# A change to a kernel

A Trainium2 kernel in raw Bass. Each change is traced through the code before it is run; then its result is given, and at the end why.

## The inputs

From the reference program:

~~~python
kernel_name = 'mk_hybrid_d1_jaxref_r4_e774d6'
~~~

The reference program's inputs, by name, type and shape:

~~~text
L0_attn_a_x: float32 [8, 2048, 256]
L0_attn_a_in_proj_w: float32 [512, 256]
L0_attn_a_sel_proj_w: float32 [2072, 256]
L0_attn_a_out_proj_w: float32 [256, 512]
L0_attn_a_A_log: float32 [8]
L0_attn_a_dt_bias: float32 [8]
L0_attn_a_rms_weight: float32 [512]
L0_attn_b_in_w: float32 [256, 768]
L0_attn_b_in_b: float32 [768]
L0_attn_b_short_w: float32 [768, 3]
L0_attn_b_short_b: float32 [768]
L0_attn_b_mlp_w1: float32 [3, 64]
L0_attn_b_mlp_b1: float32 [64]
L0_attn_b_mlp_w2: float32 [64, 64]
L0_attn_b_mlp_b2: float32 [64]
L0_attn_b_mlp_w3: float32 [64, 64]
L0_attn_b_mlp_b3: float32 [64]
L0_attn_b_mlp_wo: float32 [64, 256]
L0_attn_b_freq: float32 [1, 64]
L0_attn_b_filt_bias: float32 [256]
L0_attn_b_out_w: float32 [256, 256]
L0_attn_b_out_b: float32 [256]
L0_ffn_W_r: float32 [256, 256]
L0_ffn_W_k: float32 [256, 256]
L0_ffn_W_v: float32 [256, 256]
L0_ffn_mu_r: float32 [256]
L0_ffn_mu_k: float32 [256]
~~~

## The kernel

This version passes the check below. Parts that the changes do not touch are left out, as marked.

~~~python
import numpy as np
import concourse.bass as bass
from concourse import mybir
from collections import namedtuple
from contextlib import ExitStack
F32 = mybir.dt.float32
F32R = mybir.dt.float32r
ALU = mybir.AluOpType
ACT = mybir.ActivationFunctionType
BATCH, SEQ, DIM = 8, 2048, 256
HEADS, HEAD_U, STATE = 8, 64, 128
TOK = 128
CHUNKS = SEQ // TOK
TILES = BATCH * CHUNKS
COLS = TILES * HEADS
KT = DIM // 128
GROUP = 4
# ... lines 18 to 25 stand in the diff
TWO_PI_LO = float(2.0 * np.pi - 6.28125)
SIN_LIMIT = 3.1415925
def wait(eng, sem, value):
    if isinstance(value, int) and value <= 0:
        return
    eng.wait_ge(sem, value)
def over(ap, n):
    return ap.unsqueeze(len(ap.shape)).broadcast_to(list(ap.shape) + [n])
def normalise_tokens(nc, ctx, t):
    sb = lambda name, shape, dt=F32: ctx.enter_context(nc.sbuf_tensor(name, shape, dt))
    ps = lambda name, shape, dt=F32: ctx.enter_context(nc.psum_tensor(name, shape, dt))
    sem = lambda name: ctx.enter_context(nc.semaphore(name))
    w_scal = sb("w_scal", [128, KT, 32])
    R, GROUPS, LAGS, PEELED = 4, TILES // 4, 4, 2
    xg = [sb(f"xg{u}", [128, 4, DIM]) for u in range(R)]
    two = lambda name, shape: [sb(f"{name}{p}", shape) for p in range(2)]
# ... lines 42 to 66 left out
    with nc.Block() as block:
        @block.sync
        def _(sp):
            sp.wait_ge(consts, 1)
            sp.dma_start(w_scal[:, :, 0:24], t["w_scal"].rearrange("(k p) n -> p k n", p=128)).then_inc(w_in, 16)
# ... lines 72 to 99 left out
            g_.tensor_tensor(t["bound"][:, :], t["upto"][:, :], t["ident"][:, :], ALU.subtract)
            pool.drain()
            g_.tensor_scalar(t["bound"][:, :], t["bound"][:, :], BEYOND, None, ALU.mult)
            pool.drain()
            g_.tensor_tensor(t["bound"][:, :], t["bound"][:, :], t["ident"][:, :], ALU.add)
# ... lines 105 to 141 left out
        def _(pe):
# ... lines 143 to 162 left out
            def scalars_over(n, g, v):
# ... lines 164 to 166 left out
                nc.tensor.transpose(p_sc[p][:, :, :].rearrange("p q n -> p (q n)"), scT[p][:, :], t["ident"][:, :]).then_inc(scal_ready, 1)
# ... lines 168 to 173 left out
        def _(act):
# ... lines 175 to 185 left out
            def take_rows(n, g, v):
# ... lines 187 to 189 left out
                nc.scalar.copy(scT[p][:, :], p_scT[p][:, :]).then_inc(rows_taken, 1)
# ... lines 191 to 194 left out
            for p in range(2):
                act.wait_ge(xt_out[p], 16 * GROUPS // 2)
def scan_and_filter(nc, ctx, t):
    sb = lambda name, shape, dt=F32: ctx.enter_context(nc.sbuf_tensor(name, shape, dt))
    sem = lambda name: ctx.enter_context(nc.semaphore(name))
    HALF = SEQ // 2
    params = sb("params_all", [128, TILES, P_ALL])
# ... lines 202 to 208 stand in the diff
    params_flat = params[:, :, :].rearrange("p t n -> p (t n)")
    pos = params_flat[0:3, 0:SEQ]
    w1, w2, w3, wo = sb("mlp_w1", [3, FILT]), sb("mlp_w2", [128, FILT]), sb("mlp_w3", [128, FILT]), sb("mlp_wo", [128, DIM])
    freq_b = sb("freq_b", [128, 4])
    h, r, m = sb("mlp_h", [128, HALF]), sb("mlp_r", [128, HALF]), sb("mlp_m", [128, HALF])
    taps = sb("taps", [128, KT, TOK - 1 + SEQ])
# ... lines 215 to 217 left out
    pp = [ctx.enter_context(nc.psum_tensor(f"p_sp{k}", [128, COLS], F32)) for k in range(3)]
    ph = ctx.enter_context(nc.psum_tensor("p_mlp", [128, HALF], F32))
    names = "small_in weights_in weights_hi weights_done scan_dve scan_act scan_pe layer_out reduced sine taps_out stored".split()
    DT, LOGS, OMD, ANGLES, TURNED, PARAMS = range(1, 7)
    SOFT, EL, EXPS, SINES = range(1, 5)
    CUMULATED, SUMS, ROWS = range(1, 4)
    s = {n: sem("sf_" + n) for n in names}
    as3 = lambda ap: ap.rearrange("p (t h) -> p t h", h=HEADS)
    col = lambda at: params[:, :, at:at + HEADS]
    w_u, w_bc, in_w = t["w_u_sb"], t["w_bc_sb"], t["in_w_sb"]
    LAYERS = ((w1, pos), (w2, h), (w3, h))
    outs = ((ph, 0, 0), (pp[0], 0, 1), (pp[1], 1, 0), (pp[2], 1, 1))
    with nc.Block() as block:
        @block.sync
        def _(sp):
            by_k = lambda name: t[name].rearrange("(k p) n -> p k n", p=128)
            sp.dma_start(dt_bias[:, :], t["dt_bias"].partition_broadcast(128)).then_inc(s["small_in"], 16)
            sp.dma_start(a_neg[:, :], t["A_log"].partition_broadcast(128)).then_inc(s["small_in"], 16)
            sp.dma_start(pos, t["pos"]).then_inc(s["small_in"], 16)
            sp.dma_start(w1[:, :], t["mlp_w1"]).then_inc(s["small_in"], 16)
            for half in range(2):
                rows = slice(half * FILT, (half + 1) * FILT)
                for dst, src in ((w2, "mlp_w2"), (w3, "mlp_w3"), (wo, "mlp_wo"), (freq_b, "freq_b")):
                    sp.dma_start(dst[rows, :], t[src]).then_inc(s["small_in"], 16)
            for dst, src in ((raw_bc, by_k("w_bc")), (raw_u, by_k("w_u")), (raw_in, by_k("in_w")),
# ... lines 243 to 245 left out
                sp.dma_start(dst, src).then_inc(s["weights_in"], 16)
            sp.wait_ge(s["weights_done"], 1)
            for k in range(KT):
                sp.dma_start(taps[:, k, TOK - 1:], t["decay"][k * 128:(k + 1) * 128, :]).then_inc(s["weights_in"], 16)
# ... lines 250 to 259 stand in the diff
            w_out, rms_w, mu, mu_rest = t["w_out_sb"], t["rms_w_sb"], t["mu_sb"], t["mu_rest_sb"]
# ... lines 261 to 267 stand in the diff
            for k in range(4):
                g_.tensor_scalar(w_out[:, k, :], w_out[:, k, :], rms_w[:, k:k + 1], None, ALU.mult)
# ... lines 270 to 277 left out
            for n, (raw, (hi, lo)) in enumerate(((raw_bc, w_bc), (raw_u, w_u), (raw_in, in_w))):
                pool.wait_ge(s["weights_hi"], n + 1)
                for k in range(KT):
# ... lines 281 to 286 stand in the diff
            v_ = nc.vector
            scal = t["scal"]
# ... lines 289 to 309 left out
            v_.scalar_tensor_tensor(out=arr["m"][:, :], in0=arr["dt"][:, :], scalar=-1.0, in1=arr["dt"][:, :],
                                    op0=ALU.mult, op1=ALU.max).then_inc(s["scan_dve"], 1)
            reduce_layer(0)
            dve.wait_ge(s["scan_act"], SOFT)
# ... lines 314 to 318 left out
            v_.reciprocal(arr["m2"][:, :], arr["e2"][:, :])
            v_.tensor_tensor(as3(arr["dth"][:, :]), as3(arr["dt"][:, :]), scal[:, :, 16:24], ALU.mult)
            v_.tensor_tensor(as3(arr["a"][:, :]), as3(arr["dt"][:, :]),
                             a_neg[:, :].unsqueeze(1).broadcast_to([128, TILES, HEADS]), ALU.mult)
# ... lines 323 to 329 stand in the diff
            reduce_layer(1)
            dve.wait_ge(s["scan_pe"], CUMULATED)
            off4 = off.rearrange("p (b c h) -> p b c h", b=BATCH, c=CHUNKS)
# ... lines 333 to 341 left out
            dve.drain().then_inc(s["scan_dve"], 1)
            for shift, dst in ((0.0, turn), (0.25, arr["m"][:, :])):
# ... lines 344 to 354 left out
                if shift:
                    v_.tensor_scalar(dst, dst, 2.0 * np.pi * shift, None, ALU.add)
                    dve.drain()
                v_.tensor_scalar(dst, dst, SIN_LIMIT, -SIN_LIMIT, ALU.min, ALU.max)
# ... lines 359 to 366 stand in the diff
            v_.reciprocal(arr["e1"][:, :], arr["e2"][:, :])
            dve.drain()
            v_.scalar_tensor_tensor(out=col(P_RHO), in0=as3(arr["gam"][:, :]), scalar=TINY, in1=as3(arr["e1"][:, :]), op0=ALU.max, op1=ALU.mult)
            dve.wait_ge(s["scan_act"], SINES)
            pair = params[:, :, P_SIN:P_SIN + 16].rearrange("p t (h s) -> p t h s", s=2)
            v_.tensor_copy(col(P_COS), as3(arr["dt"][:, :]))
# ... lines 373 to 378 stand in the diff
            dve.drain().then_inc(s["scan_dve"], 1)
            reduce_layer(2)
# ... lines 381 to 387 left out
        def _(act):
            s_ = nc.scalar
            act.wait_ge(s["scan_dve"], DT)
# ... lines 391 to 396 left out
            act.drain().then_inc(s["scan_act"], 1)
            act.wait_ge(s["reduced"], 1)
            s_.activation(h[:, :], r[:, :], ACT.Sin).then_inc(s["sine"], 1)
            act.wait_ge(s["weights_in"], 16 * 11)
            for raw, (hi, lo) in ((raw_bc, w_bc), (raw_u, w_u), (raw_in, in_w)):
                s_.copy(hi[:, :, :], raw).then_inc(s["weights_hi"], 1)
            act.wait_ge(s["reduced"], 2)
# ... lines 404 to 416 stand in the diff
            s_.activation(arr["dt"][:, :], arr["m"][:, :], ACT.Sin)
            act.drain().then_inc(s["scan_act"], 1)
            act.wait_ge(s["reduced"], 3)
            s_.activation(h[:, :], r[:, :], ACT.Sin).then_inc(s["sine"], 1)
        @block.tensor
        def _(pe):
            mm = nc.tensor.matmul
            def filter_layer(layer):
                w, src = LAYERS[layer]
# ... lines 426 to 438 left out
            pe.wait_ge(s["scan_dve"], LOGS)
# ... lines 440 to 443 left out
            pe.wait_ge(s["scan_dve"], OMD)
# ... lines 445 to 450 left out
            pe.wait_ge(s["scan_dve"], ANGLES)
            for q in range(2):
                c = slice(q * 512, (q + 1) * 512)
                mm(pp[0][:, c], t["upto"][:, :], arr["a"][:, c], start=True, stop=True)
                mm(pp[1][:, c], t["after"][:, :], arr["a"][:, c], start=True, stop=True)
# ... lines 456 to 463 stand in the diff
            for bank, k, half in outs:
                rows = slice(half * FILT, (half + 1) * FILT)
                for q in range(2):
                    c = slice(q * 512, (q + 1) * 512)
                    last = mm(bank[:, c], wo[rows, k * 128:(k + 1) * 128], h[rows, c], start=True, stop=True)
                last.then_inc(s["layer_out"], 1)
def mixer_and_first_ffn(nc, ctx, t):
# ... lines 471 to 481 stand in the diff
    two = lambda name, shape, dt=F32: [sb(f"{name}{p}", shape, dt) for p in range(2)]
    xnT_raw = two("xnT_raw", [128, KT, TOK])
    xnT = [two(f"xnT{p}", [128, KT, TOK], F32R) for p in range(2)]
    par = two("par", [128, QUAD, P_ALL])
# ... lines 486 to 492 stand in the diff
    y_sq, half_sum, y_sum, ms_eps, y_rstd = sb("y_sq", [128, 512]), sb("half_sum", [128, 256]), sb("y_sum", [128, 128]), sb("ms_eps", [128, 1]), sb("y_rstd", [128, 1])
    x = two("x_quad", [128, QUAD, DIM])
    xn = {n: sb(f"xn_{n}", [128, QUAD, DIM]) for n in (1, 2)}
# ... lines 496 to 499 left out
    k_sq, gate = sb("k_sq", [128, KT, SPAN]), sb("gate", [128, QUAD, DIM])
    x2T = two("x2T", [128, KT, SPAN], F32R)
    conv, vx = sb("conv", [128, 6, SPAN]), sb("vx", [128, KT, SPAN])
    up_last, up_kept, up_before, halo, halo_more = (sb(n, [128, 6, 2]) for n in ("up_last", "up_kept", "up_before", "halo", "halo_more"))
# ... lines 504 to 515 stand in the diff
                               "residual2", "rstd2", "norm2", "x2n_over", "x2_hi", "x2_lo", "load_xnT0", "load_xnT1", "load_el0", "load_el1"), 2)
    PER_QUAD |= dict.fromkeys(BY_GROUP, 2 * QUAD)
    PER_QUAD |= dict.fromkeys(("widen", "took", "taps"), 6)
    def wait_for(eng, step, i):
        if step[:-1] in BY_GROUP:
            step, i = step[:-1], 2 * i + int(step[-1])
        each = 16 if step.startswith(("load", "store")) else 1
        wait(eng, s[step], min(i + 1, PER_QUAD.get(step, QUAD) * QUADS) * each if isinstance(i, int) else (i + 1) * each)
    def wait_loaded(eng, what, w):
        wait(eng, s[f"{what}{w.p}"], 16 * ((w.n - w.p) // 2 + 1) if isinstance(w.n, int) else 8 * (w.n + (2 - w.p)))
# ... lines 526 to 536 left out
    def bank_read(eng, uses, key, n):
        at = [name for name, _, _, _ in uses].index(key)
        if isinstance(n, int):
            for m, (_, reader, each, off) in enumerate(uses):
                wait_for(eng, reader, each * (n - (0 if m < at else 1)) + off)
        else:
            _, reader, each, off = uses[at - 1]
            wait_for(eng, reader, each * n + (off - (0 if at else each)))
    BC = "bc"
    heads = lambda ap: ap.rearrange("p (h n) -> p h n", h=GROUP)
# ... lines 547 to 549 left out
    of_group = lambda at, w, g: par[w.p][:, w.q, at + g * GROUP:at + (g + 1) * GROUP]
# ... lines 551 to 554 left out
            def tile(q, lag, step, *args):
                i = QUAD * n + q - lag
                if 0 <= i < TILES:
                    step(i, Place(i // QUAD, i % QUAD, i // QUAD % 2), *args)
            def quad(lag, step, *args):
                if 0 <= n - lag < QUADS:
                    step(n - lag, (n - lag) % 2, *args)
            body(tile, quad, n)
    with nc.Block() as block:
        @block.sync
        def _(sp):
            at = lambda n: n if isinstance(n, int) else sp.snap(n)
# ... lines 567 to 578 left out
            def load_el(i, w):
                rows_at, freed = at(i * (HEADS * TOK)), at(2 * i - 2)
                wait(sp, s["take_y"], freed)
                src = el_rows[bass.ds(rows_at, HEADS * TOK)]
# ... lines 583 to 585 left out
            def load_par(n, pp):
                par_at, freed = at(n * (QUAD * P_ALL)), at(n * QUAD - QUAD)
                taken = at(n * (2 * QUAD) - 2 * QUAD)
                wait(sp, s["carry_state"], freed)
# ... lines 590 to 595 stand in the diff
                wait(sp, s["store_x2"], stored)
                sp.dma_start(x[pp][:, :, :], rows("x", block_at)).then_inc(s[f"load_x{pp}"], 16)
# ... lines 598 to 601 left out
            def store_conv(n, pp):
                tok_at, done = at(n * SPAN), at(n * 1)
                wait_for(sp, "short_filter", done)
                sp.dma_start(flat["x0T_dram"][:, :, bass.ds(tok_at, SPAN)], conv[:, 0:KT, :]).then_inc(s["store_x0"], 16)
# ... lines 606 to 618 stand in the diff
                        quad(2, store_conv)
            rounds(body)
# ... lines 621 to 623 left out
        def _(pe):
            mm, tp = nc.tensor.matmul, nc.tensor.transpose
            pe.wait_ge(s["setup"], 1)
            def project_bc(i, w, g, c):
                wait_for(pe, "split_rest", i)
                wait_for(pe, f"rotate_{BC[c]}{1 - g}", i - 1 + g)
                for n, (p, q, k) in enumerate(SPLIT):
                    last = mm(p_bc[c][:, :], xnT[w.q % 2][p][:, k, :], w_bc[q][:, k, c * 1024 + g * W4:c * 1024 + (g + 1) * W4],
# ... lines 632 to 641 stand in the diff
                for n, (p, q, k) in enumerate(SPLIT):
                    last = mm(p_gram[:, :], xnT[w.q % 2][p][:, k, :], w_u[q][:, k, :], start=(n == 0), stop=(n == len(SPLIT) - 1))
# ... lines 644 to 650 left out
            def gram(i, w, g):
                wait_for(pe, f"copy_b{g}", i)
                wait_for(pe, f"copy_c{g}", i)
# ... lines 654 to 657 left out
                last.then_inc(s["gram"], 1)
            def outputs(i, w, g):
                wait_for(pe, f"mix{g}", i)
# ... lines 661 to 673 left out
                last.then_inc(s["outputs"], 1)
# ... lines 675 to 689 left out
            def sum_over(j, w, n, q):
                wait_for(pe, "pair_sums", j)
                bank_read(pe, BANK_POST[Y_BANK[q]], f"sum_over{q}", n)
                mm(p_post[Y_BANK[q]][:, 0:1], y_sum[:, :], t["ones"][:, 0:1], start=True, stop=True).then_inc(s["sum_over"], 1)
# ... lines 694 to 727 left out
            def x2n_over(n, pp):
# ... lines 729 to 734 left out
            def widen(n, pp, e):
# ... lines 736 to 792 left out
        def _(act):
            s_ = nc.scalar
# ... lines 795 to 799 left out
            def exponentials(i, w, g):
                wait_for(act, f"logs{g}", i)
                wait_for(act, f"mix{g}", i - 1)
                s_.activation(decay[g][:, :], p_arg[:, :], ACT.Exp).then_inc(s["exp"], 1)
            def own_bounds(i, w, g):
                wait_loaded(act, "load_par", w)
                wait_for(act, f"own{g}", i - 1)
# ... lines 807 to 809 left out
                last.then_inc(s["diagonal"], 1)
            def copy_turned(i, w, g, c):
                wait_for(act, f"over_{BC[c]}{g}", i)
                wait_for(act, f"gram{g}", i - 1)
                if c == 1:
                    wait_for(act, f"outputs{g}", i - 1)
                s_.copy(turned_t[g][c][:, :], p_tr[:, :]).then_inc(s[f"copy_{BC[c]}"], 1)
            def copy_state(i, w):
                wait_for(act, "turn_state", i)
                wait_for(act, "outputs1", i - 1)
                s_.copy(state[1 - w.q % 2][:, :], p_tr[:, :]).then_inc(s["copy_state"], 1)
            def square_y(j, w):
                wait_for(act, "take_y1", j)
                wait_for(act, "pair_sums", j - 1)
                s_.activation(y_sq[:, :], yT[w.q % 2][:, :], ACT.Square, scale=float((HEADS * HEAD_U) ** -0.5)).then_inc(s["square_y"], 1)
            def mean_square(j, w, q):
                wait_for(act, "sum_over", j)
                wait_for(act, "scan_rstd", j - 1)
                s_.activation(ms_eps[:, :], p_post[Y_BANK[q]][:, 0:1], ACT.Identity, bias=rms_eps[:, :]).then_inc(s["mean_sq"], 1)
            def normalised(n, pp, which, half):
                wait_for(act, f"rstd{which}", 2 * n + half)
                wait_for(act, "xn_over" if which == 1 else "x2n_over", 2 * (n - 1) + 1)
                for q in (2 * half, 2 * half + 1):
                    last = s_.activation(xn[which][:, q, :], x[pp][:, q, :], ACT.Identity, scale=rstd[which][:, q:q + 1], bias=shift[which][:, q:q + 1])
                last.then_inc(s[f"norm{which}"], 1)
# ... lines 835 to 843 left out
            def relu_squared(n, pp, e):
                wait_for(act, "key", 2 * n + e)
                wait_for(act, "value", 2 * (n - 1) + 1)
                s_.activation(k_sq[:, e, :], p_post[e][:, :], ACT.Relu).then_inc(s["relu"], 1)
                act.drain()
                s_.activation(k_sq[:, e, :], k_sq[:, e, :], ACT.Square).then_inc(s["key_sq"], 1)
            def tanh(n, pp, h):
                wait_for(act, "receptance", 2 * n + h)
                wait_for(act, "residual2", 2 * (n - 1) + h)
                s_.activation(gate[:, 2 * h:2 * h + 2, :], p_post[1 - h][:, :].rearrange("p (q c) -> p q c", q=2), ACT.Tanh, scale=0.5).then_inc(s["tanh"], 1)
            def x2_hi(n, pp, k):
                wait_for(act, "x2n_over", 2 * n + k)
                wait_for(act, "widen", 6 * (n - 1) + 5)
                s_.copy(x2T[0][:, k, :], p_post[k][:, :]).then_inc(s["x2_hi"], 1)
            def take_up(n, pp, e):
                wait_for(act, "widen", 6 * n + e)
                wait_for(act, "halo", n)
                wait_for(act, "short_filter", n - 1)
                if e < KT:
                    wait_for(act, "store_x0", n - 1)
                column = p_post[W_BANK[e]]
# ... lines 865 to 870 stand in the diff
                    tile(q, 1, exponentials, 1)
                    if q == 1:
                        quad(2, x2_hi, 0)
# ... lines 874 to 914 left out
        def _(pool):
            g_ = nc.gpsimd
            for p in range(2):
                g_.memset(state[p][:, :], 0.0)
                g_.memset(state_p[p][:, :], 0.0)
# ... lines 920 to 937 stand in the diff
                if c == 0:
                    wait_for(pool, "new_state", i - 2)
                g_.tensor_tensor(turned(w, g, c)[:, :], rot1[c][:, :], rot2[c][:, :], ALU.add).then_inc(s[f"turn_{BC[c]}"], 1)
            def decay_values(i, w):
                wait_for(pool, "gate_values", i)
                wait_for(pool, "new_state", i - 1)
                g_.tensor_tensor(all_heads(u_w[:, :]), all_heads(u_g[:, :]), over(param(P_W, w), HEAD_U), ALU.mult).then_inc(s["weigh_values"], 1)
# ... lines 945 to 959 left out
            def layer_rstd(n, pp, which, half):
                wait_for(pool, f"residual{which}", 4 * n + 2 * half + 1 if which == 1 else 2 * n + half)
                wait_for(pool, f"norm{which}", 2 * (n - 1) + half)
# ... lines 963 to 966 left out
                g_.tensor_tensor(shift[which][:, c], minus_mean[which][:, c], rstd[which][:, c], ALU.mult).then_inc(s[f"rstd{which}"], 1)
# ... lines 968 to 975 left out
            def before_filter(n, pp):
                wait_for(pool, "took", 6 * (n - 1) + 5)
                wait_for(pool, "short_filter", n - 1)
# ... lines 979 to 986 left out
                g_.tensor_tensor(halo[:, :, 0], halo[:, :, 0], halo_more[:, :, 0], ALU.add).then_inc(s["halo"], 1)
            split_xnT(0, Place(0, 0, 0))
            def body(tile, quad, n):
# ... lines 990 to 1002 stand in the diff
                    tile(q, 0, add_turned, 1, 0)
                    if q == 0:
# ... lines 1005 to 1013 left out
        def _(dve):
            v_ = nc.vector
            def rotate(i, w, g, c):
# ... lines 1017 to 1019 left out
                wait_loaded(dve, "load_par", w)
# ... lines 1021 to 1023 left out
                v_.tensor_tensor(parts(rot2[c][:, :]), parts(p_bc[c][:, :])[:, :, ::-1, :],
                                 over(sin.rearrange("p (h s) -> p h s", s=2), STATE // 2), ALU.mult).then_inc(s[f"rotate_{BC[c]}"], 1)
            def gate_values(i, w):
# ... lines 1027 to 1029 left out
                v_.tensor_tensor(all_heads(u_g[:, :]), all_heads(p_gram[:, :]), over(param(P_G, w), HEAD_U), ALU.mult).then_inc(s["gate_values"], 1)
            def cut_decay(i, w, g):
                wait_for(dve, f"diagonal{g}", i)
                wait_for(dve, f"exp{g}", i)
                v_.tensor_tensor(decay[g][:, :], decay[g][:, :], own[g][:, :], ALU.min).then_inc(s["own"], 1)
            def weigh_gram(i, w, g):
                wait_for(dve, f"gram{g}", i)
                wait_for(dve, f"own{g}", i)
                wait_for(dve, f"outputs{g}", i - 1)
                v_.tensor_tensor(mix[g][:, :], p_gram[:, :], decay[g][:, :], ALU.mult).then_inc(s["mix"], 1)
            def take_y(i, w, g):
                wait_for(dve, f"outputs{g}", i)
# ... lines 1042 to 1047 left out
                v_.tensor_tensor(yT[w.q % 2][:, g * H64:(g + 1) * H64], p_y[:, 0:H64], y_from[g][:, :], ALU.add).then_inc(s["take_y"], 1)
# ... lines 1049 to 1052 left out
            def moments(which, places, src, by):
# ... lines 1054 to 1060 left out
                v_.tensor_scalar(var_eps[which][:, c], mean_var[which][:, c, 1], LN_EPS, None, ALU.add).then_inc(s[by], 1)
# ... lines 1062 to 1091 left out
            def x2_lo(n, pp, k):
                wait_for(dve, "x2_hi", 2 * n + k)
                v_.tensor_tensor(x2T[1][:, k, :], p_post[k][:, :], x2T[0][:, k, :].bitcast(F32), ALU.subtract).then_inc(s["x2_lo"], 1)
            def taps(n, pp, e):
# ... lines 1096 to 1102 left out
            def short_filter(n, pp):
# ... lines 1104 to 1109 left out
                v_.tensor_tensor(by_tile(vx[:, :, :])[:, :, ::-1], by_tile(conv[:, 4:6, :]), by_tile(conv[:, 2:4, :]), ALU.mult).then_inc(s["short_filter"], 1)
# ... lines 1111 to 1154 left out
def long_convolution(nc, ctx, t):
    sb = lambda name, shape, dt=F32: ctx.enter_context(nc.sbuf_tensor(name, shape, dt))
    sem = lambda name: ctx.enter_context(nc.semaphore(name))
    U, Q, SLOTS = 4, 4, 8
    H, LAGS64 = TOK // 2, 2 * CHUNKS
    PAIRS, QUADS = DIM // 2, DIM // U
    ident = t["ident"]
# ... lines 1162 to 1186 left out
    ROW = TOK - 1 + SEQ
    taps = t["taps_dram"].rearrange("d n -> (d n)")
    with nc.Block() as block:
        @block.sync
        def _(sp):
            flat = {n: t[n].rearrange("c t n -> (c t n)") for n in ("vxT_dram", "x0T_dram", "yT_dram")}
            QUAD = U * TILES * TOK
            rows = lambda name, m: flat[name][m * QUAD:(m + 1) * QUAD].rearrange("(u t n) -> t u n", u=U, t=TILES)
            def fill(n):
                slot = n % SLOTS
                wait(sp, conv_ready, n - SLOTS + 1)
                for c in range(2):
                    src = taps[(2 * n + c) * ROW + H:(2 * n + c + 1) * ROW]
# ... lines 1200 to 1257 left out
        def _(pe):
            mm, tp = nc.tensor.matmul, nc.tensor.transpose
# ... lines 1260 to 1334 left out
def project_and_second_ffn(nc, ctx, t):
    sb = lambda name, shape, dt=F32: ctx.enter_context(nc.sbuf_tensor(name, shape, dt))
    two = lambda name, shape: [sb(f"{name}_{p}", shape) for p in range(2)]
# ... lines 1338 to 1340 left out
    R, SLOTS = 8, 4
    load_in = [ctx.enter_context(nc.semaphore(f"load{u}")) for u in range(SLOTS)]
    stored = [ctx.enter_context(nc.semaphore(f"stored{u}")) for u in range(SLOTS)]
    ident = t["ident"]
# ... lines 1345 to 1352 left out
    x_r, x_k, tanh_r, k_sq = two("x_r3", [128, KT, TOK]), two("x_k3", [128, KT, TOK]), two("tanh3", [128, DIM]), two("k_sq3", [128, KT, TOK])
# ... lines 1354 to 1357 left out
    def wait_for(eng, step, i):
        wait(eng, s[step], i + 1)
    def in_slot(sem, each, g, v, back=0):
        return sem[v % SLOTS], each * (R // SLOTS * g + (v - back) // SLOTS + 1)
    LAGS = 6
# ... lines 1363 to 1375 left out
    with nc.Block() as block:
        @block.sync
        def _(sp):
            at = lambda n: n if isinstance(n, int) else sp.snap(n)
# ... lines 1380 to 1442 left out
        def _(act):
            s_ = nc.scalar
# ... lines 1445 to 1471 left out
        def _(pe):
            mm, tp = nc.tensor.matmul, nc.tensor.transpose
# ... lines 1474 to 1513 left out
        def _(dve):
# ... lines 1515 to 1537 left out
            def output(g, v):
# ... lines 1539 to 1543 left out
                wait(dve, *in_slot(stored, 16, g, v, SLOTS))
                v_.scalar_tensor_tensor(out=out[v % SLOTS][:, :], in0=gated[p][:, :], scalar=0.5, in1=x3[v % R][:, :], op0=ALU.mult, op1=ALU.add).then_inc(s["output2"], 1)
            def body(on):
                on(0, add_and_stats)
                on(2, shift_mix)
                on(4, output)
            rounds(dve, body)
def build(nc, t):
    with ExitStack() as ctx:
        const = lambda name, dt=F32: ctx.enter_context(nc.sbuf_tensor(name, [128, 128], dt))
        for n in ("ident", "upto", "after", "ones", "nxt", "wrap", "bound"):
            t[n] = const(n)
        t["minus_half"] = ctx.enter_context(nc.sbuf_tensor("minus_half", [128, 4], F32))
# ... lines 1557 to 1562 stand in the diff
            t[n] = nc.dram_tensor(n, (DIM, TILES, TOK), F32, kind="Internal").ap()
        keepers = lambda name, shape: ctx.enter_context(nc.sbuf_tensor(name, shape, F32))
        for n in ("w_r", "w_k", "w_v"):
            t[n + "_sb"] = keepers(n + "_sb", [128, KT, DIM])
        t["mu_sb"] = keepers("mu_sb", [128, 2, KT])
        with ExitStack() as mixer:
# ... lines 1569 to 1575 stand in the diff
            with ExitStack() as early:
                t["scal"] = early.enter_context(nc.sbuf_tensor("scal", [128, TILES, 24], F32))
                with ExitStack() as c:
                    normalise_tokens(nc, c, t)
                with ExitStack() as c:
                    scan_and_filter(nc, c, t)
            with ExitStack() as c:
                mixer_and_first_ffn(nc, c, t)
        with ExitStack() as c:
# ... lines 1585 to 1591 stand in the diff
    import concourse.bacc as _bacc
    from concourse import mybir as _mybir
# ... lines 1594 to 1597 left out
    order = (_np.arange(2 * HEADS)[:, None] * STATE
             + _np.concatenate([_np.arange(0, STATE, 2), _np.arange(1, STATE, 2)])[None]).reshape(-1)
    where = _np.linspace(0.0, 1.0, SEQ, dtype=f32)
    turn = (2.0 * _np.pi * _np.linspace(0.0, SEQ - 1.0, SEQ) / SEQ).astype(f32) * f32(1e-4)
# ... lines 1602 to 1614 stand in the diff
        "w_r": a["ffn_W_r"].T, "w_k": a["ffn_W_k"].T, "w_v": a["ffn_W_v"].T,
        "mu": _np.stack([a["ffn_mu_r"].reshape(KT, 128).T, a["ffn_mu_k"].reshape(KT, 128).T], axis=1),
        "in_w": a["b_in_w"], "in_b": a["b_in_b"].reshape(-1, 128).T,
# ... lines 1618 to 1626 left out
~~~

## The check

Each version is built for the chip and then run in the instruction-level simulator with its race detector on. The run must end, and the outputs must be finite and agree with the reference within bounds. A version can fail by a data race, a semaphore race, a deadlock, NaN or inf, wrong values, a read of memory that it has not written, or a refusal by the build. The simulator fills memory that was never written with NaN and refuses most reads of bytes that still belong to an earlier tile. The race detector takes semaphore waits and drains, with what follows from them, as order. Queue order serves between TensorE's matmuls and transposes, except in the row-tile case below; on another engine it does not order a compute instruction's write after an earlier compute instruction's read, whatever the distance. It also counts as data races, when nothing orders them, two engines on one PSUM bank and 32-partition quadrant, reads included; two matmuls from different row tiles of one tiling mode into one bank and quadrant; and two Pool instructions in which different Q7 cores both read or both write the same 16 partitions, the cores being counted from each operand's start partition. A wait on an engine's compute instruction covers its earlier compute instructions. Most reads of SBUF or PSUM bytes last written under another tensor's name are refused, padding included.

## Change 1, to the kernel above

~~~diff
--- before.py
+++ after.py
@@ -18,8 +18,8 @@
 INNER = 3 * DIM
 FILT = 64
 LN_EPS, RMS_EPS = 1e-5, 1e-6
-P_COS, P_SIN, P_A, P_G, P_RHO, P_W, P_EL, P_ET, P_ALL = 0, 8, 24, 40, 48, 56, 64, 72, 76
-P_EARLY = P_G
+P_COS, P_SIN, P_G, P_RHO, P_W, P_EL, P_ET, P_ALL = 0, 8, 24, 32, 40, 48, 56, 60
+PIECES, GRID = 4, 98304.0
 BEYOND, TINY = 1e38, 1e-30
 ROUND = 12582912.0
 TWO_PI_HI = 6.28125
@@ -202,7 +202,8 @@
     arr = {n: sb("sp_" + n, [128, COLS]) for n in ("e1", "e2", "dt", "dth", "gam", "a", "m", "m2")}
     scal_flat = t["scal"][:, :, :].rearrange("p t n -> p (t n)")
     off, ang, turn = (scal_flat[:, k * COLS:(k + 1) * COLS] for k in range(3))
-    a_hi = sb("sp_a_hi", [128, COLS], F32R)
+    cum = [sb(f"sp_cum{p}", [128, COLS]) for p in range(PIECES)]
+    coarse, fine = cum[0], cum[2]
     omd = sb("sp_omd", [128, COLS + HEADS])
     dt_bias, a_neg = sb("dt_bias", [128, HEADS]), sb("a_neg", [128, HEADS])
     el_rows = arr["dth"][:, :].rearrange("p (b n) -> p b n", b=BATCH)
@@ -250,10 +251,12 @@
             sp.wait_ge(s["scan_dve"], PARAMS)
             sp.dma_start(t["params_dram"], params[:, :, :]).then_inc(s["stored"], 16)
             sp.dma_start(t["el_dram"].rearrange("(b p) n -> p b n", p=128), el_rows).then_inc(s["stored"], 16)
+            for p in range(PIECES):
+                sp.dma_start(t["cum_dram"][p].rearrange("(b c) n -> c b n", c=128), cum[p][:, :].rearrange("c (b n) -> c b n", b=BATCH)).then_inc(s["stored"], 16)
             for k in range(KT):
                 sp.wait_ge(s["taps_out"], 2 * k + 2)
                 sp.dma_start(t["taps_dram"][k * 128:(k + 1) * 128, :], taps[:, k, :]).then_inc(s["stored"], 16)
-            sp.wait_ge(s["stored"], 64)
+            sp.wait_ge(s["stored"], 16 * (4 + PIECES))
         @block.gpsimd
         def _(pool):
             g_ = nc.gpsimd
@@ -261,7 +264,6 @@
             short, in_b, all_taps_b, keep = t["short_sb"], t["in_b_sb"], t["all_taps_b_sb"], t["keep_sb"]
             g_.memset(keep[:, :], 1.0)
             g_.memset(t["rms_eps_sb"][:, :], RMS_EPS)
-            g_.tensor_copy(t["after_r"][:, :], t["after"][:, :])
             pool.drain()
             g_.memset(keep[:, :].rearrange("p (b c) -> p b c", b=BATCH)[:, :, 0], 0.0)
             pool.wait_ge(s["weights_in"], 16 * 11)
@@ -281,6 +283,13 @@
                     g_.tensor_tensor(lo[:, k, :], raw[:, k, :], hi[:, k, :].bitcast(F32), ALU.subtract)
             pool.drain()
             g_.memset(taps[:, :, 0:TOK - 1], 0.0)
+            pool.drain().then_inc(s["weights_done"], 1)
+            pool.wait_ge(s["scan_dve"], LOGS)
+            g_.tensor_scalar(coarse[:, :], arr["a"][:, :], GRID, None, ALU.add)
+            pool.drain()
+            g_.tensor_scalar(coarse[:, :], coarse[:, :], GRID, None, ALU.subtract)
+            pool.drain()
+            g_.tensor_tensor(fine[:, :], arr["a"][:, :], coarse[:, :], ALU.subtract)
             pool.drain().then_inc(s["weights_done"], 1)
         @block.vector
         def _(dve):
@@ -323,7 +332,6 @@
             dve.drain().then_inc(s["scan_dve"], 1)
             v_.tensor_tensor(arr["gam"][:, :], arr["m2"][:, :], arr["dt"][:, :], ALU.mult)
             v_.tensor_scalar(arr["m2"][:, :], arr["m2"][:, :], -1.0, 1.0, ALU.mult, ALU.add)
-            v_.tensor_copy(a_hi[:, :], arr["a"][:, :])
             dve.drain()
             v_.tensor_tensor(omd[:, 0:COLS], arr["m2"][:, :], arr["dt"][:, :], ALU.mult)
             dve.drain().then_inc(s["scan_dve"], 1)
@@ -359,8 +367,6 @@
                 dve.drain()
             dve.drain().then_inc(s["scan_dve"], 1)
             dve.wait_ge(s["weights_done"], 1)
-            v_.tensor_copy(col(P_A), as3(a_hi[:, :].bitcast(F32)))
-            v_.tensor_tensor(col(P_A + HEADS), as3(arr["a"][:, :]), as3(a_hi[:, :].bitcast(F32)), ALU.subtract)
             v_.tensor_scalar(arr["e2"][:, :], arr["e1"][:, :], 1e-30, None, ALU.max)
             v_.tensor_copy(col(P_G), as3(arr["e1"][:, :]))
             dve.drain()
@@ -373,6 +379,8 @@
             v_.tensor_copy(pair[:, :, :, 1], as3(off))
             v_.tensor_scalar(pair[:, :, :, 0], as3(off), -1.0, None, ALU.mult)
             dve.wait_ge(s["scan_act"], EXPS)
+            for k in range(2):
+                v_.tensor_tensor(cum[2 * k + 1][:, :].bitcast(F32R), pp[1 + k][:, :], cum[2 * k][:, :], ALU.subtract)
             by_seq = params[:, :, :].rearrange("p (b c) n -> p b c n", b=BATCH)
             v_.memset(by_seq[:, :, 0, P_EL:P_ALL], 0.0)
             v_.memset(el_rows[0:HEADS, :, :], 0.0)
@@ -404,13 +412,16 @@
             s_.activation(h[:, :], r[:, :], ACT.Sin).then_inc(s["sine"], 1)
             act.wait_ge(s["scan_pe"], SUMS)
             act.wait_ge(s["weights_done"], 1)
-            s_.activation(col(P_EL), as3(pp[0][:, :]), ACT.Exp).then_inc(s["scan_act"], 1)
+            s_.activation(col(P_EL), as3(pp[0][:, :]), ACT.Exp)
             s_.activation(col(P_W), as3(pp[1][:, :]), ACT.Exp)
             for e in range(2):
                 rows = slice(e * HEAD_U, (e + 1) * HEAD_U)
                 s_.activation(params[rows, :, P_ET:P_ET + HEADS // 2], as3(pp[2][rows, :])[:, :, e::2], ACT.Exp)
+            act.drain().then_inc(s["scan_act"], 1)
             act.wait_ge(s["scan_pe"], ROWS)
             s_.activation(el_rows, pp[0][:, :].rearrange("p (b n) -> p b n", b=BATCH), ACT.Exp)
+            for k in range(2):
+                s_.copy(cum[2 * k][:, :].bitcast(F32R), pp[1 + k][:, :])
             act.drain().then_inc(s["scan_act"], 1)
             act.wait_ge(s["scan_dve"], TURNED)
             s_.activation(off, turn, ACT.Sin)
@@ -456,8 +467,10 @@
                 last = mm(pp[2][:, c], t["ones"][:, :], arr["a"][:, c], start=True, stop=True)
             last.then_inc(s["scan_pe"], 1)
             pe.wait_ge(s["scan_act"], EL)
-            for b in range(BATCH):
-                last = mm(pp[0][:, b * TOK:(b + 1) * TOK], arr["a"][:, b * 128:(b + 1) * 128], t["upto"][:, :], start=True, stop=True)
+            pe.wait_ge(s["weights_done"], 2)
+            for dst, src in ((pp[0], arr["a"]), (pp[1], coarse), (pp[2], fine)):
+                for b in range(BATCH):
+                    last = mm(dst[:, b * TOK:(b + 1) * TOK], src[:, b * 128:(b + 1) * 128], t["upto"][:, :], start=True, stop=True)
             last.then_inc(s["scan_pe"], 1)
             pe.wait_ge(s["scan_act"], EXPS)
             pe.wait_ge(s["sine"], 3)
@@ -471,11 +484,12 @@
     sb = lambda name, shape, dt=F32: ctx.enter_context(nc.sbuf_tensor(name, shape, dt))
     W4 = GROUP * STATE
     H64 = GROUP * HEAD_U
+    GROUPS = HEADS // GROUP
     QUAD = 4
     QUADS = TILES // QUAD
     SPAN = QUAD * TOK
-    ident, upto, after, bound = t["ident"], t["upto"], t["after"], t["bound"]
-    w_u, w_bc, in_w, after_r = t["w_u_sb"], t["w_bc_sb"], t["in_w_sb"], t["after_r"]
+    ident, bound = t["ident"], t["bound"]
+    w_u, w_bc, in_w = t["w_u_sb"], t["w_bc_sb"], t["in_w_sb"]
     w_out, in_b, short, all_taps_b = t["w_out_sb"], t["in_b_sb"], t["short_sb"], t["all_taps_b_sb"]
     w_r, w_k, w_v, mu, mu_rest = t["w_r_sb"], t["w_k_sb"], t["w_v_sb"], t["mu_sb"], t["mu_rest_sb"]
     keep, rms_eps = t["keep_sb"], t["rms_eps_sb"]
@@ -486,7 +500,8 @@
     rot1, rot2 = two("rot1_", [128, W4]), two("rot2_", [128, W4])
     turned_b, turned_c = [two(f"turned_b{g}", [128, W4]) for g in range(2)], two("turned_c", [128, W4])
     turned_t = [two(f"turned_t{g}", [128, W4]) for g in range(2)]
-    steps = two("steps", [128, W4], F32R)
+    sums_t, sums_s = sb("sums_t", [128, GROUPS, W4], F32R), sb("sums_s", [128, 2 * QUAD, TOK], F32R)
+    ROWS = PIECES * HEADS
     decay, own, mix = two("decay", [128, W4]), two("own", [128, W4]), two("mix", [128, W4])
     u_g, u_w, state, state_p = sb("u_g", [128, 512]), sb("u_w", [128, 512]), two("state", [128, 512]), two("state_p", [128, 512])
     y_from, yT, el = two("y_from", [128, H64]), two("yT", [128, 512]), two("el", [128, 4, TOK])
@@ -504,12 +519,12 @@
     bank = [ctx.enter_context(nc.psum_tensor(f"bank{k}", [128, 512], F32)) for k in range(8)]
     p_bc, p_tr, p_arg, p_gram, p_y, p_post = bank[0:2], bank[2], bank[3], bank[4], bank[5], bank[6:8]
     p_state = p_arg
-    names = ("project_b project_c rotate_b rotate_c turn_b turn_c over_b over_c copy_b copy_c steps logs exp diagonal own gram mix outputs take_y "
+    names = ("project_b project_c rotate_b rotate_c turn_b turn_c over_b over_c copy_b copy_c logs exp diagonal own gram mix outputs take_y "
              "values gate_values weigh_values new_state fade carry_state turn_state copy_state split_hi split_rest sum_over mean_sq square_y pair_sums scan_rstd project_out "
              "residual1 rstd1 norm1 xn_over first_column shifted mixed key relu key_sq receptance tanh value gated residual2 rstd2 norm2 "
-             "x2n_over x2_hi x2_lo widen took taps halo short_filter setup load_xnT0 load_xnT1 load_par0 load_par1 load_x0 load_x1 load_el0 load_el1 "
+             "x2n_over x2_hi x2_lo widen took taps halo short_filter setup load_xnT0 load_xnT1 load_par0 load_par1 load_x0 load_x1 load_el0 load_el1 load_sums0 load_sums1 load_pick picked "
              "store_x2 store_x0 store_vx").split()
-    BY_GROUP = set(names[:19])
+    BY_GROUP = set(names[:18])
     s = {n: ctx.enter_context(nc.semaphore(n)) for n in names}
     PER_QUAD = dict.fromkeys(("store_x2", "store_x0", "store_vx", "first_column", "halo", "short_filter"), 1)
     PER_QUAD |= dict.fromkeys(("rstd1", "norm1", "xn_over", "shifted", "mixed", "key", "relu", "key_sq", "receptance", "tanh", "value", "gated",
@@ -590,6 +605,15 @@
                 wait(sp, s["take_y"], taken)
                 sp.dma_start(par[pp][:, :, :], flat["params_dram"][:, bass.ds(par_at, QUAD * P_ALL)]
                              .rearrange("p (q n) -> p q n", q=QUAD)).then_inc(s[f"load_par{pp}"], 16)
+            def load_sums(n, pp):
+                wait_for(sp, "logs1", QUAD * (n - 1) - 1)
+                for p in range(PIECES):
+                    tiles = t["cum_dram"][p, n * SPAN // TOK * HEADS:(n + 1) * SPAN // TOK * HEADS, :]
+                    at = ROWS + (pp * PIECES + p) * QUAD
+                    sp.dma_start(sums_t[at:at + QUAD, :, :].bitcast(F32), tiles.rearrange("(q g h) n -> q g (h n)", q=QUAD, g=GROUPS))\
+                        .then_inc(s[f"load_sums{pp}"], 16)
+                    sp.dma_start(sums_s[p * HEADS:(p + 1) * HEADS, pp * QUAD:(pp + 1) * QUAD, :].bitcast(F32), tiles.rearrange("(q h) n -> h q n", q=QUAD))\
+                        .then_inc(s[f"load_sums{pp}"], 16)
             def load_x(n, pp):
                 block_at, read, stored = at(n * BLOCK), at(2 * n - 2), at(16 * n - 16)
                 wait(sp, s["norm2"], read)
@@ -606,13 +630,16 @@
                 sp.dma_start(flat["vxT_dram"][:, :, bass.ds(tok_at, SPAN)], vx[:, :, :]).then_inc(s["store_vx"], 16)
             for i in range(2):
                 load_xnT(i, Place(0, i, 0))
+            sp.dma_start(gate[0:2 * ROWS, :, :], t["pick"].rearrange("r (q n) -> r q n", q=QUAD)).then_inc(s["load_pick"], 16)
             load_par(0, 0)
+            load_sums(0, 0)
             def body(tile, quad, n):
                 for q in range(QUAD):
                     tile(q, -2, load_xnT)
                     tile(q, 0, load_el)
                     if q == 1:
                         quad(-1, load_par)
+                        quad(-1, load_sums)
                         quad(2, store_x2)
                         quad(0, load_x)
                     if q == 3:
@@ -632,10 +659,10 @@
                               start=(n == 0), stop=(n == len(SPLIT) - 1))
                 last.then_inc(s[f"project_{BC[c]}"], 1)
             def decay_logs(i, w, g):
-                wait_for(pe, f"steps{g}", i)
+                wait(pe, s["picked"], 1)
+                wait(pe, s[f"load_sums{w.p}"], 16 * 2 * PIECES * (w.n // 2 + 1))
                 bank_read(pe, BANK_ARG, f"logs{g}", i)
-                mm(p_arg[:, :], after_r[:, :], steps[0][:, :], start=True, stop=False)
-                mm(p_arg[:, :], after_r[:, :], steps[1][:, :], start=False, stop=True).then_inc(s["logs"], 1)
+                mm(p_arg[:, :], sums_s[:, w.p * QUAD + w.q, :], sums_t[:, g, :], start=True, stop=True).then_inc(s["logs"], 1)
             def project_u(i, w):
                 wait_for(pe, "split_rest", i)
                 bank_read(pe, BANK_GRAM, "values", i)
@@ -865,6 +892,10 @@
                 s_.activation(up_last[:, e, :], column[:, SPAN - 2:SPAN], ACT.Identity, bias=in_b[:, e:e + 1])
                 s_.activation(conv[:, e, :], column[:, :], ACT.Identity, scale=short[:, e, 2:3], bias=all_taps_b[:, e:e + 1]).then_inc(s["took"], 1)
             split_xnT(0, Place(0, 0, 0))
+            act.wait_ge(s["load_pick"], 16)
+            s_.copy(sums_t[0:ROWS, :, :], gate[0:ROWS, :, :].rearrange("r q n -> r (q n)").rearrange("r (g n) -> r g n", g=GROUPS))
+            s_.copy(sums_s[ROWS:2 * ROWS, :, :], gate[ROWS:2 * ROWS, :, :].rearrange("r q n -> r (q n)").rearrange("r (m n) -> r m n", n=TOK))
+            act.drain().then_inc(s["picked"], 1)
             def body(tile, quad, n):
                 for q in range(QUAD):
                     tile(q, -1, split_xnT)
@@ -920,18 +951,14 @@
             g_.memset(x_last[:, :], 0.0)
             g_.memset(minus_one[:, :], -1.0)
             g_.memset(up_last[:, :, :], 0.0)
+            pool.drain()
+            g_.memset(sums_t[2 * ROWS:, :, :].bitcast(F32), 0.0)
+            g_.memset(sums_s[2 * ROWS:, :, :].bitcast(F32), 0.0)
             pool.drain().then_inc(s["setup"], 1)
             def split_xnT(i, w):
                 wait_for(pool, "split_hi", i)
                 g_.tensor_tensor(xnT[w.q % 2][1][:, :, :], xnT_raw[w.q % 2][:, :, :], xnT[w.q % 2][0][:, :, :].bitcast(F32),
                                  ALU.subtract).then_inc(s["split_rest"], 1)
-            def masked_steps(i, w, g):
-                wait_loaded(pool, "load_par", w)
-                wait_for(pool, f"logs{1 - g}", i - 1 + g)
-                for p in range(2):
-                    last = g_.tensor_tensor(heads(steps[p][:, :]), upto[:, :].unsqueeze(1).broadcast_to([128, GROUP, TOK]),
-                                            over(of_group(P_A + p * HEADS, w, g), TOK), ALU.mult)
-                last.then_inc(s["steps"], 1)
             def add_turned(i, w, g, c):
                 wait_for(pool, f"rotate_{BC[c]}{g}", i)
                 wait_for(pool, f"over_{BC[c]}{g}", i - 1)
@@ -990,13 +1017,11 @@
                 for q in range(QUAD):
                     tile(q, -1, split_xnT)
                     tile(q, 2, pair_sums)
-                    tile(q, 0, masked_steps, 0)
                     tile(q, 0, add_turned, 0, 1)
                     tile(q, 1, decay_values)
                     tile(q, 0, add_turned, 0, 0)
                     tile(q, 1, fade_state)
                     tile(q, 2, scan_rstd)
-                    tile(q, 0, masked_steps, 1)
                     tile(q, 0, add_turned, 1, 1)
                     if q == 0:
                         quad(2, layer_rstd, 2, 0)
@@ -1557,6 +1582,7 @@
         t["xnT_dram"] = nc.dram_tensor("xnT_dram", (TILES, 128, KT, TOK), F32, kind="Internal").ap()
         t["params_dram"] = nc.dram_tensor("params_dram", (128, TILES, P_ALL), F32, kind="Internal").ap()
         t["el_dram"] = nc.dram_tensor("el_dram", (COLS, TOK), F32, kind="Internal").ap()
+        t["cum_dram"] = nc.dram_tensor("cum_dram", (PIECES, COLS, TOK), F32, kind="Internal").ap()
         t["taps_dram"] = nc.dram_tensor("taps_dram", (DIM, TOK - 1 + SEQ), F32, kind="Internal").ap()
         t["x2_dram"] = nc.dram_tensor("x2_dram", (TILES * TOK, DIM), F32, kind="Internal").ap()
         for n in ("x0T_dram", "vxT_dram", "yT_dram"):
@@ -1569,7 +1595,6 @@
             weight = lambda name, shape, dt=F32: mixer.enter_context(nc.sbuf_tensor(name, shape, dt))
             for n, width in (("w_u", 512), ("w_bc", 2048), ("in_w", INNER)):
                 t[n + "_sb"] = [weight(f"{n}{p}", [128, KT, width], F32R) for p in range(2)]
-            t["after_r"] = weight("after_r", [128, 128], F32R)
             for n, shape in (("w_out", [128, 4, DIM]), ("rms_w", [128, 4]), ("in_b", [128, 6]), ("short", [128, 6, 4]), ("all_taps_b", [128, 6]),
                              ("mu_rest", [128, 2, KT]), ("keep", [128, TILES // 4]), ("rms_eps", [128, 1])):
                 t[n + "_sb"] = weight(n, shape)
@@ -1585,7 +1610,7 @@
             long_convolution(nc, c, t)
         with ExitStack() as c:
             project_and_second_ffn(nc, c, t)
-_OWN = ("x", "w_scal", "dt_bias", "A_log", "pos", "mlp_w1", "mlp_w2", "mlp_w3", "mlp_wo", "freq_b", "decay",
+_OWN = ("x", "pick", "w_scal", "dt_bias", "A_log", "pos", "mlp_w1", "mlp_w2", "mlp_w3", "mlp_wo", "freq_b", "decay",
         "w_u", "w_bc", "w_out", "rms_w", "w_r", "w_k", "w_v", "mu", "in_w", "in_b", "short", "filt_bias", "out_w", "out_b")
 def kernel(**inputs):
     import numpy as _np
@@ -1602,13 +1627,15 @@
     pos = _np.stack([where, _np.cos(turn), -_np.sin(turn)]).astype(f32)
     deltas = _np.linspace(_np.log(0.01) / 1.5, _np.log(0.01) / 0.3, DIM).astype(f32)
     decay = _np.exp(-where[None, :] * _np.abs(deltas)[:, None]).astype(f32)
+    heads, tiles = _np.tile(_np.eye(HEADS), (PIECES, 1)), _np.eye(HEADS).reshape(2, 1, HEADS // 2, HEADS).repeat(PIECES, axis=1).reshape(-1, HEADS)
+    pick = _np.concatenate([-heads, tiles]).repeat(TOK, axis=1).astype(f32)
     arrays = {
         "x": a["a_x"].reshape(TILES * TOK, DIM),
         "w_scal": a["a_sel_proj_w"][2 * HEADS * STATE:].T,
         "dt_bias": a["a_dt_bias"], "A_log": a["a_A_log"],
         "pos": pos, "mlp_w1": a["b_mlp_w1"], "mlp_w2": a["b_mlp_w2"], "mlp_w3": a["b_mlp_w3"], "mlp_wo": a["b_mlp_wo"],
         "freq_b": _np.stack([a["b_freq"][0], a["b_mlp_b1"], a["b_mlp_b2"], a["b_mlp_b3"]], axis=1),
-        "decay": decay,
+        "decay": decay, "pick": pick,
         "w_u": a["a_in_proj_w"].T,
         "w_bc": a["a_sel_proj_w"][order].T,
         "w_out": a["a_out_proj_w"].T, "rms_w": a["a_rms_weight"].reshape(-1, 128).T,
~~~

### Trace

1. Hunks in order.
- Constants: `P_A` and `P_EARLY` go, `P_ALL` becomes 60; `PIECES, GRID = 4, 98304.0` arrive.
- Scan stage: `a_hi` is replaced by `cum[0..3]`, [128,1024] each, with `coarse` = cum[0] and `fine` = cum[2].
- Scan sync: four stores into `cum_dram`; final `stored` count 16*(4+4).
- Scan Pool: the `after_r` copy goes; coarse/fine are computed after LOGS; `weights_done` gets a second increment.
- Scan Vector: `a_hi` work goes; cum[0] and cum[2] are subtracted from pp[1], pp[2] into cum[1] and cum[3].
- Scan Scalar: the EL increment moves to a drain after all three Exps; copies into cum[0], cum[2].
- Scan PE: ROWS becomes 24 matmuls into pp[0..2].
- Mixer: `steps` goes; `sums_t` [128,2,512] and `sums_s` [128,8,128] arrive, with semaphores `load_sums0/1`, `load_pick`, `picked`; BY_GROUP is cut at 18.
- Mixer sync: `load_sums`, and a `pick` load into `gate`.
- Mixer PE: `decay_logs` is one matmul. Scalar: two pick copies. Pool: memsets of rows 64 and up; `masked_steps` goes.
- build/host: `cum_dram`, `pick`; `after_r` goes.

2. Scan Pool against the others. Pool waits LOGS (2) on `scan_dve`, and Vector reaches LOGS without the `weights_done` wait, which comes only after TURNED. So no cycle. `weights_done` is raised only by Pool, first to 1, then to 2; the sync, Scalar and Vector waits for 1 and the PE wait for 2 are each met by increments in Pool order. The three Pool instructions are separated by drains. `a + 98304 - 98304` rounds to 1/128, since 98304 lies in [2^16, 2^17). This closes.

3. Are pp[1] and pp[2] overwritten while still being read? Scalar now raises EL with `act.drain().then_inc(s["scan_act"], 1)` after the Exps of pp[0], pp[1] and pp[2], and PE waits EL before ROWS. After ROWS, Scalar copies pp[1], pp[2] into cum[0], cum[2], whose previous reader, PE, has finished by ROWS. EXPS (3) is still the next drain, so the count is unchanged. Vector waits EXPS, then reads pp[1], pp[2].

4. PE next writes pp[1], pp[2] in `outs` after EXPS and `sine` 3. Does that cover Vector's reads? `sine` 3 follows `reduced` 3, raised in `reduce_layer(2)`, which is after Vector's PARAMS drain. Ordered. Each Vector subtraction has one PSUM input, which the Trainium skill's PSUM page allows.

5. Stores: sync waits PARAMS, which follows Vector's drain, and Scalar's copies precede EXPS, on which Vector waited. `stored` gets 2 + 4 + 2 = 8 DMAs, 128 = 16*8. In `cum_dram`, row b*128+c is column b*128+c; ROWS puts that column on partition c, block b. Agreed.

6. Smaller `params`: 128*60 = 7680 floats. `pos` takes 2048, the raw weights are 4096 + 1024 + 1536. Do they fit? Their placement (lines 215 to 217) is left out. That `taps` is filled only after `weights_done` suggests part sits there; 2048+1024+1536 = 4608 would fit. No finding can rest on it.

7. The new formula. ROWS = 32. `sums_s` rows 0 to 31 hold cum by (piece, head) and `sums_t` rows 0 to 31 hold -1 selectors: the sum gives -cum[s]. `sums_t` rows 32 + (pp*4+p)*4 + q hold cum of tile q; `pick` has (2,4,4) rows by 8, one-hot at pp*4+q, for `sums_s` rows 32 to 63. The result is cum[t]-cum[s], what the old product gave for s<t. For s>t it is positive and Exp may reach inf, but `bound` is zero there and `ALU.min` in `cut_decay` brings it to 0 if the unseen `own` lines keep that zero. Values agree where all 128 contracted rows are finite.

8. Who writes each row of `sums_t` before the first read? The matmul is `mm(p_arg[:, :], sums_s[:, w.p * QUAD + w.q, :], sums_t[:, g, :], ...)`: all 128 partitions.
- Rows 0 to 31: Scalar copy, covered by `picked`.
- Rows 64 to 127: `g_.memset(sums_t[2 * ROWS:, ...])`, covered by `setup`.
- Rows 32 to 47: `load_sums(0, 0)`, at = 32, 36, 40, 44, covered by `load_sums0` >= 16*2*4*1 = 128 (8 DMAs).
- Rows 48 to 63: only `load_sums(1, 1)`, at = 32 + (4+p)*4 = 48, 52, 56, 60.
For tile 0, w.p = 0, so `decay_logs` waits `load_sums0` only. Nothing in it waits for `load_sums1`. A zero selector does not help: the operand is still read, and NaN times 0 is NaN.

9. Could `load_sums(1, 1)` have landed anyway? It is issued in round 0 at q == 1 by `quad(-1, load_sums)`. Before it the sync queue passes load_xnT(2), load_el(0), load_xnT(3), load_el(1) and load_par(1). The free-buffer waits of `load_xnT` are left out; a two-deep `xnT_raw` would make load_xnT(3) wait for the split of tile 1. Scalar's split of tile 1 sits in the body, after `picked`. Eight more DMAs then each have a fixed cost of about 2 µs by the Trainium skill's DMA page, mostly completion receipt. `decay_logs(0,0)` needs `picked`, `load_sums0` and a first use of its bank; its exact place in the PE body is left out, but group-0 Pool work on it was at lag 0 before. So the read probably precedes the landing, and those rows are then unwritten, or last written under an earlier stage's tensor name.

10. The same access in steady state. `load_sums(n)` waits `logs1` of tile 4*(n-1)-1, the last tile of quad n-2. It then writes the other parity's 16 rows of `sums_t` while quad n-1's matmuls read all 128 rows. For n = 2: wait for tile 3, write rows 32 to 47, while tiles 4 to 7 read rows 0 to 127. Nothing orders the write with most of these reads. So there is also a data race on every schedule. `sums_s` is safe from this: the matmul takes one column block m, and the DMA writes blocks of the other parity.

11. Remaining places. `gate` is filled by `load_pick`, read by Scalar, then drained before any tanh on that engine. The pick copies start at partitions 0 and 32. The semaphore names up to `take_y` count 18 after `steps` goes, matching `names[:18]`. The F32 bitcasts keep the sync DMAs from casting, which the Trainium skill's DMA page permits only from GpSimd. Whether the build accepts F32R operands filled by such a DMA is not settled by the skill.

12. Weighing. Both faults come from contracting over both parities' rows while waiting for one. The very first `decay_logs` meets rows 48 to 63 that only the later load fills, and the race shows only when the later write meets the earlier read. With the DMA latency on its side the unwritten read is expected first; if the load happened to land in time, the unordered DMA write would be reported as a data race instead. The forecast is a failure by a read of unwritten or stale bytes, with a data race as the runner-up.

Verdict before the run: it reads memory that it has not written, or goes out of bounds (chance of passing: 4 in 100).

### Result

The version failed with a data race.

~~~text
RaceCondition: Single-core race (core 0)
READ(sums_t) without proper synchronization with prior op WRITE(sums_t) that updates load_sums1 to 16, but this READ only waited on load_sums1 >= 0. The prior op is SDMA packets on HWDGE queue of SP (qSPDynamicHW) engines 0,1,2,3 (#85 on engine 0).
Prior Instruction I-1391 :  SP DMACopy out=[dt.float32@sums_t_set+49152:[[1024, 4], [1, 1024]]] in=[dt.float32@cum_dram_set+4096:[[1024, 4], [1, 1024]]] queue=qSPDynamicHW mode=Copy oob_is_err=True cce_op=AluOpType.bypass single_packet=False ant_dge_precooked=True  update:S[load_sums1]+=16
Current Instruction I-2667 :  PE Matmult wait:S[load_sums0]>=128 out=[dt.float32@bank3_set:[[512, 128], [1, 512]]] in=[dt.float32r@sums_t_set:[[1024, 128], [1, 512]], dt.float32r@sums_s_set:[[1024, 128], [1, 128]]] start_tensor_calc=True stop_tensor_calc=True tile_size=(128, 128) tile_position=(0, 0)  update:S[logs]++1
~~~

## Trying a fix

Steps 8 and 10 of the trace found this fault. The matmul I-2667 waits load_sums0>=128 yet reads all 128 partitions of sums_t, among them the rows that I-1391 writes at byte 49152, 48 rows of 1024 bytes, if the offset is so counted, and signals on load_sums1. The repair must confine each matmul to its own parity's rows.

~~~diff
--- before.py
+++ after.py
@@ -501,5 +501,5 @@
     turned_b, turned_c = [two(f"turned_b{g}", [128, W4]) for g in range(2)], two("turned_c", [128, W4])
     turned_t = [two(f"turned_t{g}", [128, W4]) for g in range(2)]
-    sums_t, sums_s = sb("sums_t", [128, GROUPS, W4], F32R), sb("sums_s", [128, 2 * QUAD, TOK], F32R)
+    sums_t, sums_s = sb("sums_t", [128, GROUPS, W4], F32R), sb("sums_s", [128, QUAD, TOK], F32R)
     ROWS = PIECES * HEADS
     decay, own, mix = two("decay", [128, W4]), two("own", [128, W4]), two("mix", [128, W4])
@@ -610,8 +610,9 @@
                 for p in range(PIECES):
                     tiles = t["cum_dram"][p, n * SPAN // TOK * HEADS:(n + 1) * SPAN // TOK * HEADS, :]
-                    at = ROWS + (pp * PIECES + p) * QUAD
+                    base = pp * 2 * ROWS
+                    at = base + ROWS + p * QUAD
                     sp.dma_start(sums_t[at:at + QUAD, :, :].bitcast(F32), tiles.rearrange("(q g h) n -> q g (h n)", q=QUAD, g=GROUPS))\
                         .then_inc(s[f"load_sums{pp}"], 16)
-                    sp.dma_start(sums_s[p * HEADS:(p + 1) * HEADS, pp * QUAD:(pp + 1) * QUAD, :].bitcast(F32), tiles.rearrange("(q h) n -> h q n", q=QUAD))\
+                    sp.dma_start(sums_s[base + p * HEADS:base + (p + 1) * HEADS, :, :].bitcast(F32), tiles.rearrange("(q h) n -> h q n", q=QUAD))\
                         .then_inc(s[f"load_sums{pp}"], 16)
             def load_x(n, pp):
@@ -631,5 +632,6 @@
             for i in range(2):
                 load_xnT(i, Place(0, i, 0))
-            sp.dma_start(gate[0:2 * ROWS, :, :], t["pick"].rearrange("r (q n) -> r q n", q=QUAD)).then_inc(s["load_pick"], 16)
+            for base in (0, 2 * ROWS):
+                sp.dma_start(gate[base:base + 2 * ROWS, :, :], t["pick"].rearrange("r (q n) -> r q n", q=QUAD)).then_inc(s["load_pick"], 16)
             load_par(0, 0)
             load_sums(0, 0)
@@ -663,5 +665,7 @@
                 wait(pe, s[f"load_sums{w.p}"], 16 * 2 * PIECES * (w.n // 2 + 1))
                 bank_read(pe, BANK_ARG, f"logs{g}", i)
-                mm(p_arg[:, :], sums_s[:, w.p * QUAD + w.q, :], sums_t[:, g, :], start=True, stop=True).then_inc(s["logs"], 1)
+                base = w.p * 2 * ROWS
+                used = slice(base, base + ROWS + PIECES * QUAD)
+                mm(p_arg[:, :], sums_s[used, w.q, :], sums_t[used, g, :], start=True, stop=True).then_inc(s["logs"], 1)
             def project_u(i, w):
                 wait_for(pe, "split_rest", i)
@@ -893,7 +897,9 @@
                 s_.activation(conv[:, e, :], column[:, :], ACT.Identity, scale=short[:, e, 2:3], bias=all_taps_b[:, e:e + 1]).then_inc(s["took"], 1)
             split_xnT(0, Place(0, 0, 0))
-            act.wait_ge(s["load_pick"], 16)
-            s_.copy(sums_t[0:ROWS, :, :], gate[0:ROWS, :, :].rearrange("r q n -> r (q n)").rearrange("r (g n) -> r g n", g=GROUPS))
-            s_.copy(sums_s[ROWS:2 * ROWS, :, :], gate[ROWS:2 * ROWS, :, :].rearrange("r q n -> r (q n)").rearrange("r (m n) -> r m n", n=TOK))
+            act.wait_ge(s["load_pick"], 32)
+            for base in (0, 2 * ROWS):
+                s_.copy(sums_t[base:base + ROWS, :, :], gate[base:base + ROWS, :, :].rearrange("r q n -> r (q n)").rearrange("r (g n) -> r g n", g=GROUPS))
+                ones_at = slice(base + ROWS, base + ROWS + PIECES * QUAD)
+                s_.copy(sums_s[ones_at, :, :], gate[ones_at, 0:2, :].rearrange("r q n -> r (q n)").rearrange("r (m n) -> r m n", n=TOK))
             act.drain().then_inc(s["picked"], 1)
             def body(tile, quad, n):
@@ -952,7 +958,4 @@
             g_.memset(minus_one[:, :], -1.0)
             g_.memset(up_last[:, :, :], 0.0)
-            pool.drain()
-            g_.memset(sums_t[2 * ROWS:, :, :].bitcast(F32), 0.0)
-            g_.memset(sums_s[2 * ROWS:, :, :].bitcast(F32), 0.0)
             pool.drain().then_inc(s["setup"], 1)
             def split_xnT(i, w):
~~~

Parity 0 uses partitions 0 to 47 and parity 1 uses 64 to 111, each with its own selectors, so load_sums0 or load_sums1 covers every loaded row of its matmul. The memsets become unnecessary, and sums_s halves. The new risks are float32r matmuls on 64-row tiles, whose turns in the p_arg bank rest on bank_read, and a numerical or ordering fault that the first race hid. A pass is more likely than not. Chance of passing: 66 in 100.

The patched version produced NaN or inf.

~~~text
NonfiniteError: dt.float32@bank3_set:[[512, 128], [1, 512]]_acted has 11337 nonfinite elements, 17.29888916015625%
~~~

### A second try, on top of the first

The run no longer reports the first race; a second fault that it hid now shows. The message names the activated bank3, with 11337 nonfinite elements, 17.3 percent of 128 by 512. Bank3 is p_arg, and exponentials applies ACT.Exp straight to it. The removed masked product left exactly 0 for t before s. The new matmul gives cum[t]-cum[s] there, which is positive because the decay logs are negative, and a large one overflows before cut_decay can take the minimum. The line that set this off is the new product in decay_logs. A repair can hold the exponent at or below 0 before Exp. Relu of the negated argument, then Exp with scale -1, gives exp(min(arg, 0)). Here the Scalar step is chosen.

~~~diff
--- before.py
+++ after.py
@@ -832,5 +832,7 @@
                 wait_for(act, f"logs{g}", i)
                 wait_for(act, f"mix{g}", i - 1)
-                s_.activation(decay[g][:, :], p_arg[:, :], ACT.Exp).then_inc(s["exp"], 1)
+                s_.activation(decay[g][:, :], p_arg[:, :], ACT.Relu, scale=-1.0)
+                act.drain()
+                s_.activation(decay[g][:, :], decay[g][:, :], ACT.Exp, scale=-1.0).then_inc(s["exp"], 1)
             def own_bounds(i, w, g):
                 wait_loaded(act, "load_par", w)
~~~

Valid entries keep their argument, and the others become Exp(0) = 1, as under the masked product, before cut_decay cuts them. The drain orders the in-place pair, as in relu_squared, and the exp increment still follows both instructions, so p_arg is released and decay published as before. What remains is the tolerance of the rounded sums and a later ordering fault on the 64-row tiles. A pass is likely. Chance of passing: 80 in 100.

The patched version passed the check.

The check reports neither the race nor the nonfinite values, on one passing run; the patched version was not run on a chip. The patch cures both faults and keeps the double buffer. Its price is a second copy of the -1 selectors in `sums_t`, a second load of `pick`, and a second Scalar pass with a drain per group. Three readings need correction. "The repair must confine each matmul": waits that order the loads of both parities with every matmul would also remove the race, but they would give up the double buffer. "48 rows of 1024 bytes": a row of `sums_t` is 1024 float32 elements, so the offset counts elements. "Steps 8 and 10": step 10's write is a different, later one. That the logs "are negative" rests on left-out lines.

## Why change 1 failed

The check takes only waits and drains, with what follows from them, as order between a DMA and a matmul. Before the change Pool wrote the whole of `steps`, and the PE waited for `steps` before it read them.

The check also requires finite results, and the run shows that it applies this to the output of an activation, before any later instruction. A later `ALU.min` therefore does not excuse an overflow in `Exp`. The old masked operands kept the argument at 0 where t comes before s.

On a chip the effect of the race is unclear: the foreign rows meet zero selectors in `sums_s`, so finite bytes, old or new, add nothing. Leftover NaN or inf patterns could spoil the sum.

The trace in hindsight. Step 8's account of the rows is right; steps 9 and 12 classified the fault wrongly. Step 9 says the read "probably precedes the landing", a latency guess. The landing of `load_sums(1, 1)` and the matmul are unordered whichever comes first, which by the check's rule is already a data race. Step 12's "the race shows only when the later write meets the earlier read" is false for the same reason: the reported race is this write before this read.

Step 10's second race, `load_sums(2, 0)` writing rows 32 to 47 beside quad 1's reads, holds by the code but was not reported. The patched version lacks it: quad 1 reads rows 64 to 111, and rows 32 to 47 are rewritten only after `logs1` of tile 3. It also never reads the rows that step 8 found unwritten.

Step 7 saw that `Exp` may reach inf but counted on `cut_decay` to remove it. The run with the first patch shows that the inf itself fails the check. Whether that inf would harm the output on a chip is not shown: `cut_decay` takes the minimum with `own` before `mix` uses `decay`, and the lines that fill `own` are left out.

To carry over. When both halves of a double buffer share the partitions one matmul contracts over, check its wait against every row it reads; a zero selector makes a row of finite bytes harmless to the sum, not ordered. An in-flight fill that no wait orders with the read is a data race by this check, whichever lands first. When a mask moves from before `Exp` to after it, check that the unmasked argument cannot overflow.
